# A change to a kernel

A Trainium2 kernel in raw Bass. Each change is traced through the code before it is run; then its result is given, and at the end why.

## The inputs

From the reference program:

~~~python
kernel_name = 'mk_prb_d1_jaxref_r4_9857e3'
_drawn_inputs = setup_inputs
def setup_inputs(seed: int=0):
    np.random.seed(seed)
    _w = jnp.asarray
    def _L0_attn_setup():
        import jax, jax.numpy as jnp
        import numpy as np
        import math
        DIM, NHEAD, WINDOW = (256, 16, 128)
        DK = DIM // NHEAD
        key = jax.random.key(seed)
        k1, k2, k3 = jax.random.split(key, 3)
        x = jax.random.normal(k1, (4, 512, DIM), dtype=jnp.float32)
        w_qkv = jax.random.normal(k2, (3 * DIM, DIM), dtype=jnp.float32) * (1.0 / math.sqrt(DIM))
        w_proj = jax.random.normal(k3, (DIM, DIM), dtype=jnp.float32) * (1.0 / math.sqrt(DIM))
        return {'x': x, 'w_qkv': w_qkv, 'w_proj': w_proj}
    _L0_attn_in = _L0_attn_setup()
    def _L0_ffn_setup():
        import jax, jax.numpy as jnp
        import numpy as np
        B, S, H, I, E, K = (2, 128, 256, 128, 64, 8)
        key = jax.random.key(seed)
        ks = jax.random.split(key, 8)
        return {'hidden_states': jax.random.normal(ks[0], (B, S, H), dtype=jnp.float32), 'router_w': jax.random.normal(ks[1], (H, E), dtype=jnp.float32) * 0.02, 'shared_gate_w': jax.random.normal(ks[2], (H, I), dtype=jnp.float32) * 0.02, 'shared_up_w': jax.random.normal(ks[3], (H, I), dtype=jnp.float32) * 0.02, 'shared_down_w': jax.random.normal(ks[4], (I, H), dtype=jnp.float32) * 0.02, 'expert_gate_k': jax.random.normal(ks[5], (E, H, I), dtype=jnp.float32) * 0.02, 'expert_up_k': jax.random.normal(ks[6], (E, H, I), dtype=jnp.float32) * 0.02, 'expert_down_k': jax.random.normal(ks[7], (E, I, H), dtype=jnp.float32) * 0.02}
    _L0_ffn_in = _L0_ffn_setup()
    _d = {'L0_attn_x': _L0_attn_in['x'], 'L0_attn_w_qkv': _L0_attn_in['w_qkv'], 'L0_attn_w_proj': _L0_attn_in['w_proj'], 'L0_ffn_router_w': _L0_ffn_in['router_w'], 'L0_ffn_shared_gate_w': _L0_ffn_in['shared_gate_w'], 'L0_ffn_shared_up_w': _L0_ffn_in['shared_up_w'], 'L0_ffn_shared_down_w': _L0_ffn_in['shared_down_w'], 'L0_ffn_expert_gate_k': _L0_ffn_in['expert_gate_k'], 'L0_ffn_expert_up_k': _L0_ffn_in['expert_up_k'], 'L0_ffn_expert_down_k': _L0_ffn_in['expert_down_k']}
    _x0 = _d['L0_attn_x']
    _d['L0_attn_x'] = jax.random.normal(jax.random.fold_in(jax.random.key(seed), 1), (4, 1024, 256), dtype=_x0.dtype)
    del _x0
    return _d
def setup_inputs(seed=0):
    import zlib
    import numpy as np
    out = dict(_drawn_inputs(seed))
    spreads = {}
    factors = {'L0_ffn_router_w': 8.0,
     'L0_ffn_shared_gate_w': 4.846,
     'L0_ffn_shared_up_w': 4.784,
     'L0_ffn_shared_down_w': 4.809,
     'L0_ffn_expert_gate_k': 8.0,
     'L0_ffn_expert_up_k': 8.0,
     'L0_ffn_expert_down_k': 8.0}
    for name, (base, spread) in spreads.items():
        noise = np.random.default_rng([zlib.crc32(name.encode()), seed]).standard_normal(out[name].shape)
        drawn = base * np.exp(spread * noise) if base else spread * noise
        out[name] = jnp.asarray(drawn.astype(out[name].dtype))
    for name, factor in factors.items():
        out[name] = (out[name] * factor).astype(out[name].dtype)
    return out
~~~

## The kernel

This version passes the check below. Parts that the changes do not touch are left out, as marked.

~~~python
from contextlib import ExitStack
from itertools import count
import numpy as np
import concourse.bass as bass
from concourse import mybir
F32 = mybir.dt.float32
BF16 = mybir.dt.bfloat16
I32 = mybir.dt.int32
ALU = mybir.AluOpType
ACT = mybir.ActivationFunctionType
AX = mybir.AxisListType
P = 128
B, T, D = 4, 1024, 256
NTOK = B * T
NTILE = NTOK // P
NH, DK = 16, 16
TT = T // P
NE, K, I = 64, 8, 128
# ... lines 19 to 21 left out
CH = 512
# ... lines 23 to 26 left out
KS = 6 * DK
KM = KS + 2
NU = B * NH
HG = 4
NG = NU // HG
# ... lines 32 to 36 left out
NACC = 4
XR = 16
WR = 8
MB = 3
E_F, AT_F, LOAD_F, SRC_F = range(4)
NFIELD = 4
NEW_BIT, PLACE_BIT = 7, 8
class Chain:
    def __init__(self, engine, semaphore, base=0):
        self.engine, self.semaphore, self.base, self.n = engine, semaphore, base, 0
    def done(self, instruction):
        instruction.then_inc(self.semaphore, 1)
        self.n += 1
    def wait(self):
        self.engine.wait_ge(self.semaphore, self.base + self.n)
def project(nc, ctx, x, w_qk, w_vr, c_f32, c_ids, keep):
    qk_d, rows_d, slots_d, meta_d, acc_d = keep["dram"]
    ident, cb, v_sb, meta, idx8, zeros, banks, fill_done = keep["sbuf"]
    before, ones_b = cb[:, P:2 * P], cb[:, 2 * P:3 * P]
    def sb(name, shape, dt=F32):
        return ctx.enter_context(nc.sbuf_tensor(name, shape, dt))
    def sem(name):
        return ctx.enter_context(nc.semaphore(name))
# ... lines 60 to 100 left out
    with nc.Block() as block:
        @block.sync
        def _(sp):
            def load(c, j):
                sp.dma_start(xin[:, j, :, :], x[bass.ds(c * TPC, TPC), :, :].rearrange("n p c -> p n c")
                             ).then_inc(x_in[j], 16)
# ... lines 107 to 114 left out
            def step(c, b, j, last):
# ... lines 116 to 118 left out
                for o in range(4):
                    sp.wait_ge(lo_ready, c * 4 + o + 3)
                    dst = qk_d[:, bass.ds(b * D + (o % 2) * P, P), o // 2, j * CH:(j + 1) * CH
                               ].rearrange("s p t -> p s t")
                    for first, n, part in SLOTS[o // 2]:
                        src = parts[:, j, o, part:part + 1, :].to_broadcast([P, n, CH]) if o < 2 else \
                            parts[:, j, o, part:part + n, :]
                        sp.dma_start(dst[:, first:first + n, :], src).then_inc(parts_out[j], 16)
# ... lines 127 to 135 left out
        def _(act):
            def copy_xT(c, j):
                act.wait_ge(turned, c + 2)
                nc.scalar.copy(xT[:, j, :, :], keep["psum"][:, 0:2, :]).then_inc(xT_ready, 1)
            def step(c, b, j, last):
# ... lines 141 to 148 left out
                for o in range(5):
# ... lines 150 to 153 left out
                    if o > 0:
                        act.wait_ge(rest_ready, c * 4 + o + 2)
                        nc.scalar.copy(parts[:, j, o - 1, 1, :], rest[:, (o - 1) % 2, :]).then_inc(mid_ready, 1)
# ... lines 157 to 188 left out
        def _(dve):
# ... lines 190 to 222 left out
            def normalise(c, b, j):
                dve.wait_ge(dve_a, c * VN + VN)
                dve.wait_ge(xn_copied, c + 1)
                if not (isinstance(c, int) and c == 0):
                    dve.wait_ge(turned, c)
                for t in range(TPC):
                    done = nc.vector.tensor_scalar(xn[:, j, t, :], xin[:, j, t, :], small[:, 5, t:t + 1],
                                                   small[:, 9, t:t + 1], ALU.subtract, ALU.mult)
                done.then_inc(xn_ready, 1)
# ... lines 232 to 260 left out
            def count(c):
# ... lines 262 to 266 left out
                nc.vector.tensor_tensor(base[:, bass.ds(c + 1, 1), :], base[:, bass.ds(c, 1), :],
                                        banks[7][:, 0:NE].unsqueeze(1), ALU.add).then_inc(dve_c, 1)
# ... lines 269 to 288 left out
            nc.vector.tensor_copy(ident[:, :], consts[:, 0:P]).then_inc(consts_ready, 1)
# ... lines 290 to 300 left out
        def _(pe):
# ... lines 302 to 308 left out
            def count(c):
# ... lines 310 to 313 left out
                nc.tensor.matmul(banks[6][:, 0:TPC * NE], before, tiles(TPC), start=True, stop=False,
                                 skip_group_check=True)
# ... lines 316 to 349 left out
def end_routing(nc, dve, chain, keep, last_ready, slots_ready, meta_ready):
    consts, chosen, base, slot, blk, blk_i, junk, top8, cols, meta_c = keep["routing"]
    idx8, blk_table = keep["sbuf"][4], keep["fill"][1]
# ... lines 353 to 371 left out
    chain.done(nc.vector.tensor_tensor(mine, mine, starts.unsqueeze(1).to_broadcast([P, NTILE, NE]), ALU.add))
# ... lines 373 to 375 left out
    for n in range(NTILE):
# ... lines 377 to 379 left out
    for c in range(MB):
        for f, of, col in ((0, one, c), (1, some, c), (2, some, MB + c)):
            chain.done(nc.vector.scalar_tensor_tensor(
                junk[:, :], ends, consts[:, 6 * P + col:6 * P + col + 1], of, ALU.is_le, ALU.mult,
                accum_out=cols[:, f, c:c + 1]))
# ... lines 385 to 408 left out
    chain.done(nc.vector.tensor_tensor(meta_c[:, LOAD_F, :], cols[:, 3, :], cols[:, 5, :], ALU.add))
    chain.wait()
    dve.sem_inc(meta_ready, 1)
def attend(nc, ctx, keep, onorm, x, w_proj, res, wp, m_in):
    qk_d, rows_d, slots_d, meta_d, acc_d = keep["dram"]
    ident, cb, v_sb, meta, idx8, zeros, banks, fill_done = keep["sbuf"]
    template, blk_table = keep["fill"]
    ident_b, mask_prev, mask_next = (cb[:, k * P:(k + 1) * P] for k in (0, 3, 4))
    def sb(name, shape, dt=F32):
        return ctx.enter_context(nc.sbuf_tensor(name, shape, dt))
    def sem(name):
        return ctx.enter_context(nc.semaphore(name))
# ... lines 421 to 445 stand in the diff
    s2_ready, p_ready, pv_done, o_read = sem("s2_ready"), sem("p_ready"), sem("pv_done"), sem("o_read")
    rows_in, scattered = sems("rows_in", RR), sems("scattered", RR)
    dve_tick, mask_ready, dve_r = sem("dve_tick"), sem("mask_ready"), sem("dve_r")
    last_ready, slots_ready, meta_ready, meta_out, meta_in = (
        sem("last_ready"), sem("slots_ready"), sem("meta_ready"), sem("meta_out"), sem("meta_in"))
# ... lines 451 to 504 stand in the diff
            sp.wait_ge(meta_in, 16)
        @block.tensor
        def _(pe):
            def masks(bank, i, n):
                if i > 0:
                    last = nc.tensor.matmul(banks[bank][:, 0:P], ident_b, mask_prev, start=False,
                                            stop=(i == TT - 1), skip_group_check=True)
                if i < TT - 1:
# ... lines 513 to 618 stand in the diff
            nc.vector.memset(va[:, :, :, DK:DK + 1], 1.0).then_inc(va_const, 1)
            nc.vector.tensor_copy(mask_q[:, 0:P], mask_prev).then_inc(mask_ready, 1)
# ... lines 621 to 688 stand in the diff
                last_regs, any_regs = ([pool.alloc_register(f"{name}{8 * i + k}") for k in range(8)]
                                       for name in ("last_block", "any_block"))
                pool.load(last_regs, blk_table[0:1, 0, 8 * i:8 * i + 8])
                pool.load(any_regs, blk_table[0:1, 1, 8 * i:8 * i + 8])
                for k in range(8):
                    at = bass.RuntimeValue.of_register_unchecked(last_regs[k], min_val=0, max_val=NB_ROUTED - 1)
                    some = bass.RuntimeValue.of_register_unchecked(any_regs[k], min_val=0, max_val=1)
                    pool.dma_start(slots_d[bass.ds(at * P, P), :], template[:, :], cond=some).then_inc(filled, 16)
            def load(i, j):
                if not is_first(i) or j >= RR:
                    pool.wait_ge(scattered[j % RR], i * (16 * K) + (16 * K) * (j // RR))
                    pool.sem_inc(pool_tick, 1)
                pool.dma_start(row_ring[:, j % RR, :], rows_d[bass.ds(i * (RR * P) + j * P, P), :]
                               ).then_inc(rows_in[j % RR], 16)
            def scatter(i, j):
                pool.wait_ge(rows_in[j], i * 16 + 16)
                pool.sem_inc(pool_tick, 1)
                nc.gpsimd.tensor_copy(idx_ring[:, j, :].unsqueeze(1), idx8[:, bass.ds(i * RR + j, 1), :]
                                      ).then_inc(idx_ready, 1)
                pool.wait_ge(idx_ready, i * RR + (j + 1))
                pool.sem_inc(pool_tick, 1)
                for k in range(K):
                    nc.gpsimd.indirect_dma_start(
                        out=slots_d, out_offset=bass.IndirectOffsetOnAxis(ap=idx_ring[:, j, k:k + 1], axis=0),
                        in_=row_ring[:, j, :], in_offset=None).then_inc(scattered[j], 16)
            def step(i, last):
                for j in range(RR):
# ... lines 716 to 722 stand in the diff
            for i in range(NE // 8):
                fill(i)
            pool.wait_ge(slots_ready, 1)
            pool.wait_ge(fill_done, 16)
            pool.wait_ge(filled, 16 * NE)
            step(0, False)
            with pool.Fori(1, NTILE // RR - 1) as i:
                step(i, False)
            step(NTILE // RR - 1, True)
            for j in range(RR):
                pool.wait_ge(scattered[j], 16 * K * (NTILE // RR))
def merge(nc, ctx, keep, onorm, res, wp, m_in, loads):
    ident, banks = keep["sbuf"][0], keep["sbuf"][6]
    def sb(name, shape, dt=F32):
        return ctx.enter_context(nc.sbuf_tensor(name, shape, dt))
    def sem(name):
        return ctx.enter_context(nc.semaphore(name))
# ... lines 740 to 744 left out
    with nc.Block() as block:
        @block.sync
        def _(sp):
            loads["half"](sp, 0, 0)
        @block.gpsimd
        def _(pool):
            pool.sem_inc(turned, 2)
            with pool.Fori(0, B) as b:
                for t in range(TT):
                    pool.wait_ge(turned, b * TT + t + 1)
                    pool.sem_inc(tick, 1)
                    src = onorm[:, bass.ds(b * (4 * TT), 4 * TT), :].rearrange("p (g t) c -> p g t c", g=4)[:, :, t, :]
# ... lines 757 to 759 left out
        def _(pe):
            def turn(b, t):
                pe.wait_ge(turned_read, b * TT + t)
                pe.wait_ge(stage_ready, b * TT + t + 1)
                for h in range(2):
                    last = nc.tensor.transpose(banks[t % 2][:, h * P:(h + 1) * P],
                                               stage[:, t % 2, h * P:(h + 1) * P], ident[:, :])
# ... lines 767 to 779 left out
            pe.wait_ge(m_in, 16 * (1 + HG))
            pe.wait_ge(stage_ready, 1)
            for h in range(2):
                last = nc.tensor.transpose(banks[0][:, h * P:(h + 1) * P], stage[:, 0, h * P:(h + 1) * P], ident[:, :])
            last.then_inc(turned, 1)
            with pe.Fori(0, B - 1) as b:
# ... lines 786 to 797 left out
        def _(dve):
            dve.sem_inc(proj_read, 2)
            dve.wait_ge(m_in, 16 * (1 + HG))
# ... lines 801 to 805 left out
def expert_loads(nc, ctx, keep, w_exp):
# ... lines 807 to 809 left out
    x_in = [ctx.enter_context(nc.semaphore(f"xb_in{i}")) for i in range(XR)]
    w_in = [ctx.enter_context(nc.semaphore(f"wb_in{i}")) for i in range(WR)]
    acc_free, y_ready = ctx.enter_context(nc.semaphore("acc_free")), ctx.enter_context(nc.semaphore("y_ready"))
# ... lines 813 to 817 left out
    def half(sp, i, h):
        first = isinstance(i, int) and i == 0
        src = fields(sp, 8, i, 8 * h, SRC_F, EMPTY)
        load = fields(sp, 8, i, 8 * h, LOAD_F, (WR << PLACE_BIT) - 1)
        for k in range(8):
            r = 8 * h + k
            if not first:
                sp.wait_ge(acc_free, i * XR + (r - XR + NACC + 1))
            sp.dma_start(xb[:, r, :], slots_d[bass.ds(src[k] * P, P), :]).then_inc(x_in[r], 16)
# ... lines 827 to 830 left out
            sp.dma_start(wb[:, bass.ds(place * WCOLS, WCOLS)],
                         w_exp[bass.ds(expert, 1), :, :].rearrange("e p n -> p (e n)"),
                         cond=(load[k] >> NEW_BIT) & 1).then_inc(w_in[r % WR], 16)
    return {"xb": xb, "wb": wb, "x_in": x_in, "w_in": w_in, "acc_free": acc_free, "y_ready": y_ready,
            "fields": fields, "half": half}
def experts(nc, ctx, keep, loads, w_exp):
    qk_d, rows_d, slots_d, meta_d, acc_d = keep["dram"]
    ident, cb, v_sb, meta, idx8, zeros, banks, fill_done = keep["sbuf"]
    def sb(name, shape, dt=F32):
        return ctx.enter_context(nc.sbuf_tensor(name, shape, dt))
    def sem(name):
        return ctx.enter_context(nc.semaphore(name))
    def sems(name, n):
        return [sem(f"{name}{i}") for i in range(n)]
# ... lines 845 to 853 left out
    added = sems("added", NACC)
# ... lines 855 to 862 left out
    def exists(i, r):
        return not (isinstance(i, int) and i == LAST) or r < XR
    def every(engine, step):
        step(0)
        with engine.Fori(1, LAST) as i:
            step(i)
        step(LAST)
    with nc.Block() as block:
# ... lines 871 to 877 left out
            def step(i):
                for h in range(XR // 8):
                    if not first(i) or h > 0:
                        loads["half"](sp, i, h)
                    if isinstance(i, int):
                        load_shared((2 if i == LAST else 0) + h)
# ... lines 884 to 887 left out
        def _(pe):
# ... lines 889 to 904 left out
            def turn_a(i, r):
                pe.wait_ge(act_ready, i * XR + r + 1)
                nc.tensor.transpose(banks[PA + r % 2][:, 0:P], a_sb[:, r % 2, :], ident[:, :]).then_inc(pa_ready, 1)
# ... lines 908 to 913 left out
            def step(i):
                for r in range(XR):
                    k = r % 8
                    if k == 0:
                        at = fields(pe, 10 if exists(i, r + 9) else 8, i, r, AT_F, (WR - 1) * WCOLS)
                    if exists(i, r + 3):
                        turn_x(i, r + 3)
                    if exists(i, r + 2):
                        gate_up(i, r + 2, at[k + 2])
                    if exists(i, r + 1):
                        turn_a(i, r + 1)
                    down(i, r, at[k])
# ... lines 926 to 946 left out
            def step(i):
                for r in range(XR):
                    if exists(i, r + 3):
                        copy_x(i, r + 3)
                    if exists(i, r + 2):
                        silu(i, r + 2)
# ... lines 953 to 959 left out
        def _(dve):
# ... lines 961 to 973 left out
            def step(i):
                for r in range(XR):
                    k = r % 8
                    if k == 0:
                        e = fields(dve, 10 if exists(i, r + 9) else 8, i, r, E_F, NE - 1)
                    if exists(i, r + 1):
                        copy_a(i, r + 1)
                    if exists(i, r + 2):
                        product(i, r + 2, e[k + 2])
                    dve.wait_ge(acc_free, i * XR + r + 1)
                    dve.wait_ge(y_ready, i * XR + r + 1)
                    nc.vector.tensor_copy(ys[:, r % NACC, :], banks[Y + r % 2][:, 0:D]).then_inc(ys_ready, 1)
# ... lines 986 to 991 left out
        def _(pool):
            def step(i):
                for r in range(XR):
                    if not first(i) or r >= NACC:
                        pool.wait_ge(added[r % NACC], i * (16 * XR // NACC) + 16 * (r // NACC))
                    pool.sem_inc(acc_free, 1)
                    pool.wait_ge(ys_ready, i * XR + r + 1)
                    pool.sem_inc(tick, 1)
                    nc.gpsimd.indirect_dma_start(
                        out=acc_d[r % NACC],
                        out_offset=bass.IndirectOffsetOnAxis(ap=xb[:, r, ID_COL:ROW].bitcast(I32), axis=0),
                        in_=ys[:, r % NACC, :], in_offset=None, compute_op=ALU.add).then_inc(added[r % NACC], 16)
            every(pool, step)
            for r in range(NACC):
                pool.wait_ge(added[r], 16 * (NB_ROUTED // NACC))
def finish(nc, ctx, keep, res, out):
    qk_d, rows_d, slots_d, meta_d, acc_d = keep["dram"]
    ident, banks = keep["sbuf"][0], keep["sbuf"][6]
    def sb(name, shape, dt=F32):
        return ctx.enter_context(nc.sbuf_tensor(name, shape, dt))
    def sem(name):
        return ctx.enter_context(nc.semaphore(name))
    def sems(name, n):
        return [sem(f"{name}{i}") for i in range(n)]
# ... lines 1016 to 1025 left out
    x_placed, acc_in = sem("x_placed"), sems("acc_in", S // 2)
# ... lines 1027 to 1035 left out
    def exists(q, t):
        return (t >= 0 or not first(q)) and (t < S or not (isinstance(q, int) and q == NQ - 1))
    def every(engine, step):
        step(0)
        with engine.Fori(1, NQ - 1) as q:
            step(q)
        step(NQ - 1)
    with nc.Block() as block:
        @block.sync
        def _(sp):
            def load(q, j):
                for k in range(NACC):
                    sp.dma_start(acc[:, j, k, :, :], acc_d[k][bass.ds(q * (S * P) + j * (2 * P), 2 * P), :]
                                 .rearrange("(n p) c -> p n c", p=P)).then_inc(acc_in[j], 16)
# ... lines 1050 to 1056 left out
        def _(pe):
# ... lines 1058 to 1073 left out
            def turn_a(q, t):
# ... lines 1075 to 1077 left out
                nc.tensor.transpose(banks[PA + t % 2][:, 0:P], a_sb[:, t % 2, :], ident[:, :]).then_inc(pa_ready, 1)
# ... lines 1079 to 1084 left out
            def step(q):
                for t in range(S):
                    if exists(q, t + 2):
                        turn_x(q, t + 2)
                    if exists(q, t + 1):
                        gate_up(q, t + 1)
                    turn_a(q, t)
                    if exists(q, t - 1):
                        down(q, t - 1)
# ... lines 1094 to 1100 left out
        def _(act):
# ... lines 1102 to 1117 left out
            def step(q):
                for t in range(S):
                    if exists(q, t + 2):
                        copy_x(q, t + 2)
                    if exists(q, t + 1):
                        silu(q, t + 1)
                    if t % 2 == 1 and exists(q, t - 2):
                        store(q, t // 2 - 1)
            def store(q, j):
                act.wait_ge(sum_ready, q * (S // 2) + (j + 1))
                act.dma_start(out[bass.ds(q * S + 2 * j, 2), :, :].rearrange("n p c -> p n c"),
                              res[:, bass.ds(q * S + 2 * j, 2), :]).then_inc(stored, 16)
# ... lines 1130 to 1137 left out
            act.wait_ge(stored, 16 * (NTILE // 2))
        @block.gpsimd
        def _(pool):
            with pool.Fori(0, NQ) as q:
                for j in range(S // 2):
                    pool.wait_ge(acc_in[j], q * (16 * NACC) + 16 * NACC)
# ... lines 1144 to 1146 left out
        def _(dve):
# ... lines 1148 to 1158 left out
            def add_y(q, t):
                j = t // 2
                dve.wait_ge(acc_in[j], q * (16 * NACC) + 16 * NACC)
# ... lines 1162 to 1175 left out
            def step(q):
                for t in range(S):
                    copy_a(q, t)
                    if exists(q, t + 1):
                        product(q, t + 1)
                    if exists(q, t - 1):
                        add_y(q, t - 1) if t > 0 else add_y_before(q)
                    if t % 2 == 0 and exists(q, t - 2):
                        add_pair(q, t // 2 - 1)
# ... lines 1185 to 1194 left out
def build(nc, x, w_qk, w_vr, w_proj, w_exp, c_f32, c_ids, out):
    with ExitStack() as ctx:
        def sb(name, shape, dt=F32):
            return ctx.enter_context(nc.sbuf_tensor(name, shape, dt))
        def dram(name, shape, dt=F32):
            return nc.dram_tensor(name, shape, dt, kind="Internal").ap()
        psum = ctx.enter_context(nc.psum_tensor("psum", [P, 8, 512], F32))
        keep = {
# ... lines 1203 to 1212 left out
            "sbuf": (sb("ident", [P, P]), sb("consts_bf16", [P, 5 * P], BF16), sb("v_sb", [P, NU, TT, DK]),
                     sb("block_table_row", [1, NFIELD, MB * P], I32), sb("slots_of_tokens", [P, NTILE, K], I32),
                     sb("zeros", [P, 1024]), [psum[:, i, :] for i in range(8)],
                     ctx.enter_context(nc.semaphore("fill_done"))),
# ... lines 1217 to 1219 left out
        res, wp = sb("res", [P, NTILE, D]), sb("wp", [P, 2, D])
        m_in = ctx.enter_context(nc.semaphore("m_in"))
        with ExitStack() as inner:
            onorm = inner.enter_context(nc.sbuf_tensor("onorm", [P, NG * TT, HG * DK], F32))
# ... lines 1224 to 1275 left out
~~~

## The check

Each version is built for the chip and then run in the instruction-level simulator with its race detector on. The run must end, and the outputs must be finite and agree with the reference within bounds. A version can fail by a data race, a semaphore race, a deadlock, NaN or inf, wrong values, a read of memory that it has not written, or a refusal by the build. The simulator fills memory that was never written with NaN and refuses most reads of bytes that still belong to an earlier tile.

## Change 1, to the kernel above

~~~diff
--- before.py
+++ after.py
@@ -421,25 +421,26 @@
     def sems(name, n):
         return [sem(f"{name}{i}") for i in range(n)]
     RR = 4
-    qk = sb("qk", [KM, HG, 2, T], BF16)
-    qT, kT = qk[:, :, 0, :], qk[:, :, 1, :]
+    LA = TT + 1
+    HT = TT // 2
+    HTOK = HT * P
+    qk = sb("qk", [KM, 2, HG, 2, T], BF16)
     va = sb("va", [P, HG, TT, 32])
     mask_q = sb("mask_q", [P, 3 * P])
     masked = sb("masked", [P, 2, 3 * P])
-    nmax = sb("nmax", [P, HG, TT])
-    nmax_b = sb("nmax_b", [P, HG, 2, TT], BF16)
-    nmaxT = sb("nmaxT", [2 * TT, HG, P], BF16)
-    pT = sb("pT", [P, 4, 3 * P])
+    nmax = sb("nmax", [P, 2, HG, HT])
+    nmax_b = sb("nmax_b", [P, 2, 2, HG, HT], BF16)
+    nmaxT = sb("nmaxT", [2 * HG * HT, 2, P], BF16)
+    pT = sb("pT", [P, 2 * HG, 3 * P])
     oT = sb("oT", [P, T])
-    rec = sb("rec", [P, TT // 2, HG])
+    rec = sb("rec", [P, HT, HG])
     row_ring = sb("row_ring", [P, RR, ROW])
     idx_ring = sb("idx_ring", [P, RR, K], I32)
     S1, S2, OB = 0, 3, 5
     misc = banks[7]
     misc_b = misc.bitcast(BF16)
-    both_o = keep["psum"][:, OB:OB + 2, :]
     va_const, va_ready = sem("va_const"), sem("va_ready")
-    qk_in, nrow_in = sems("qk_in", HG), sems("nrow_in", HG)
+    qk_in, nrow_in = [sems("qk_in_a", 2), sems("qk_in_b", 2)], sems("nrow_in", 2)
     s1_ready, s1_free = sem("s1_ready"), sem("s1_free")
     hi_done, nmax_ready, misc_ready, misc_free, rec_ready = (
         sem("hi_done"), sem("nmax_ready"), sem("misc_ready"), sem("misc_free"), sem("rec_ready"))
@@ -451,54 +452,82 @@
     idx_ready, pool_tick, cleared, filled = sem("idx_ready"), sem("pool_tick"), sem("cleared"), sem("filled")
     def is_first(g):
         return isinstance(g, int) and g == 0
-    def maxima_write(g, hh):
-        return 1 + hh if is_first(g) else g * 6 - 1 + (0, 2, 4, 5)[hh]
-    def outputs_write(g, half):
-        return g * 6 - 1 + (1, 3)[half]
+    def reach(engine, semaphore, value):
+        if not isinstance(value, int) or value > 0:
+            engine.wait_ge(semaphore, value)
     def window(i):
         return max(i - 1, 0), min(i + 2, TT)
+    def q_ahead(g, j):
+        ahead, i = divmod(j + LA, TT)
+        return None if isinstance(g, int) and g + ahead >= NG else (ahead, i)
+    def outputs_write(g, half):
+        return g * 4 + half - (2 if isinstance(g, int) and g == NG else 0)
+    def maxima_write(g, half):
+        return g * 4 + 2 + half
+    def every(engine, group):
+        for q in range(2):
+            group(0, q)
+        with engine.Fori(1, NG // 2 - 1) as b:
+            for q in range(2):
+                group(b, q)
+        for q in range(2):
+            group(NG // 2 - 1, q)
     with nc.Block() as block:
         @block.sync
         def _(sp):
-            def load(u, hh):
-                sp.dma_start(qk[0:KS, hh, :, :].rearrange("p s t -> p (s t)"),
-                             qk_d[:, bass.ds(u * DK, DK), :, :].rearrange("n d s t -> n d (s t)")
-                             ).then_inc(qk_in[hh], 16)
-            def maxima(hh, write):
+            def load(g, q, half):
+                for hh in range(HG):
+                    sp.dma_start(qk[0:KS, q, hh, :, half * HTOK:(half + 1) * HTOK],
+                                 qk_d[:, bass.ds(g * (HG * DK) + hh * DK, DK), :, half * HTOK:(half + 1) * HTOK]
+                                 .rearrange("n d s t -> n d s t")).then_inc(qk_in[q][half], 16)
+            def maxima(q, half, write):
                 sp.wait_ge(misc_free, write + 1)
-                sp.dma_start(qT[KS:KM, hh, :].rearrange("s (t q) -> s t q", t=TT), nmaxT[:, hh, :]
-                             ).then_inc(nrow_in[hh], 16)
+                for hh in range(HG):
+                    for s in range(2):
+                        sp.dma_start(qk[KS + s:KS + s + 1, q, hh, 0, half * HTOK:(half + 1) * HTOK],
+                                     nmaxT[s * HG * HT + hh * HT:s * HG * HT + (hh + 1) * HT, half, :]
+                                     ).then_inc(nrow_in[half], 16)
             def clear(g, k):
                 sp.dma_start(acc_d[k][bass.ds(g * (NTOK // NG), NTOK // NG), :].rearrange("(p n) c -> p (n c)", p=P),
                              zeros[:, 0:NTOK // NG * D // P]).then_inc(cleared, 16)
-            def group(g, last):
-                for hh in range(HG):
-                    if not (last and hh > 0):
-                        if not is_first(g) or hh > 0:
-                            sp.wait_ge(s2_ready, g * (HG * TT) + hh * TT)
-                        load(g * HG + hh + 3, (hh + 3) % HG)
-                    if not (last and hh == HG - 1):
-                        maxima((hh + 1) % HG, maxima_write(g, hh))
-                    clear(g, hh)
-                    if last:
-                        n = NTILE // HG
-                        sp.dma_start(res[:, hh * n:(hh + 1) * n, :],
-                                     x[hh * n:(hh + 1) * n, :, :].rearrange("n p c -> p n c")).then_inc(m_in, 16)
-            for hh in range(3):
-                load(hh, hh)
+            def group(b, q):
+                g = b * 2 + q
+                if not is_first(g):
+                    if not (isinstance(g, int) and g == NG - 1):
+                        sp.wait_ge(s2_ready, g * (HG * TT))
+                        load(g + 1, 1 - q, 1)
+                    maxima(q, 1, g * 4 - 1)
+                for k in range(NACC):
+                    clear(g, k)
+                if q_ahead(g, 0) is not None:
+                    maxima(1 - q, 0, maxima_write(g, 0))
+                if not (isinstance(g, int) and g >= NG - 2):
+                    sp.wait_ge(s2_ready, g * (HG * TT) + HG * (HT + 1))
+                    load(g + 2, q, 0)
+            load(0, 0, 0)
+            load(0, 0, 1)
+            load(1, 1, 0)
+            load(1, 1, 1)
             sp.dma_start(slots_d[EMPTY * P:(EMPTY + 1) * P, :], template[:, :]).then_inc(fill_done, 16)
-            maxima(0, 0)
-            group(0, False)
-            group(1, False)
+            maxima(0, 0, 0)
+            maxima(0, 1, 1)
+            group(0, 0)
+            group(0, 1)
             sp.wait_ge(meta_ready, 1)
             sp.dma_start(meta_d.rearrange("f (c p) -> p f c", p=P), keep["routing"][9][:, :, :],
                          allow_slow_non_contiguous=True).then_inc(meta_out, 16)
-            with sp.Fori(2, NG - 1) as g:
-                group(g, False)
+            with sp.Fori(1, NG // 2 - 1) as b:
+                for q in range(2):
+                    group(b, q)
             sp.wait_ge(meta_out, 16)
             sp.dma_start(meta[:, :, :], meta_d.unsqueeze(0)).then_inc(meta_in, 16)
             sp.dma_start(wp[:, :, :], w_proj).then_inc(m_in, 16)
-            group(NG - 1, True)
+            group(NG // 2 - 1, 0)
+            for k in range(HG):
+                n = NTILE // HG
+                sp.dma_start(res[:, k * n:(k + 1) * n, :],
+                             x[k * n:(k + 1) * n, :, :].rearrange("n p c -> p n c")).then_inc(m_in, 16)
+            group(NG // 2 - 1, 1)
             for k in range(NACC):
                 sp.dma_start(acc_d[k][NTOK:NTOK + P, :], zeros[:, 0:D]).then_inc(cleared, 16)
             sp.wait_ge(cleared, 16 * (NG + 1) * NACC)
@@ -513,106 +542,143 @@
                     last = nc.tensor.matmul(banks[bank][:, n - P:n], ident_b, mask_next, start=False, stop=True,
                                             skip_group_check=True)
                 return last
-            def scores_q(g, ahead, i):
-                hh, n = ahead % HG, ahead * TT + i
+            def scores_q(g, q, i, hh):
                 lo, hi = window(i)
-                back = {0: 2, 1: 2, 2: 5}.get(i, 3)
-                if not is_first(g) or n >= back:
-                    pe.wait_ge(s1_free, g * (HG * TT) + (n - back + 1))
-                nc.tensor.matmul(banks[S1 + i % 3][:, 0:(hi - lo) * P], qT[0:KS, hh, i * P:(i + 1) * P],
-                                 kT[0:KS, hh, lo * P:hi * P], start=True, stop=True).then_inc(s1_ready, 1)
-            def scores_k(g, hh, j):
+                m = i * HG + hh
+                back = {0: 2, 1: 2, 2: 5}.get(m, 3)
+                reach(pe, s1_free, g * (HG * TT) + (m - back + 1))
+                nc.tensor.matmul(banks[S1 + m % 3][:, 0:(hi - lo) * P], qk[0:KS, q, hh, 0, i * P:(i + 1) * P],
+                                 qk[0:KS, q, hh, 1, lo * P:hi * P], start=True, stop=True).then_inc(s1_ready, 1)
+            def scores_k(g, q, j, hh):
                 lo, hi = window(j)
-                if not is_first(g) or hh > 0 or j > 1:
-                    pe.wait_ge(p_ready, g * (HG * TT) + (hh * TT + j - 1))
-                nc.tensor.matmul(banks[S2 + j % 2][:, 0:(hi - lo) * P], kT[0:KM, hh, j * P:(j + 1) * P],
-                                 qT[0:KM, hh, lo * P:hi * P], start=True, stop=False, skip_group_check=True)
-                masks(S2 + j % 2, j, (hi - lo) * P).then_inc(s2_ready, 1)
-            def values(g, n):
-                hh, j = n // TT % HG, n % TT
+                reach(pe, p_ready, g * (HG * TT) + (j * HG + hh - 1))
+                nc.tensor.matmul(banks[S2 + hh % 2][:, 0:(hi - lo) * P], qk[0:KM, q, hh, 1, j * P:(j + 1) * P],
+                                 qk[0:KM, q, hh, 0, lo * P:hi * P], start=True, stop=False, skip_group_check=True)
+                masks(S2 + hh % 2, j, (hi - lo) * P).then_inc(s2_ready, 1)
+            def values(g, j, part):
                 lo, hi = window(j)
-                pe.wait_ge(p_ready, g * (HG * TT) + (n + 1))
-                for bank in range(2):
-                    a, b = max(lo, 4 * bank), min(hi, 4 * bank + 4)
+                cut = HT if lo < HT < hi else lo + 2
+                a, b = ((lo, cut), (cut, hi))[part]
+                for hh in range(HG):
                     if a < b:
+                        bank = a // HT
                         last = nc.tensor.matmul(
-                            banks[OB + bank][32 * hh:32 * hh + 32, (a - 4 * bank) * P:(b - 4 * bank) * P],
-                            va[:, hh, j, :], pT[:, j % 4, (a - lo) * P:(b - lo) * P],
-                            start=(j == (0, 3)[bank]), stop=(j == (4, 7)[bank]), skip_group_check=True)
-                last.then_inc(pv_done, 1)
-            def turn_maxima(g, ahead, write):
-                pe.wait_ge(nmax_ready, g * HG + (ahead + 1))
-                if not (isinstance(write, int) and write == 0):
-                    pe.wait_ge(misc_free, write)
-                nc.tensor.transpose(misc_b[0:2 * TT, 0:P],
-                                    nmax_b[:, ahead % HG, :, :].rearrange("p s t -> p (s t)"),
+                            banks[OB + bank][32 * hh:32 * hh + 32, (a - HT * bank) * P:(b - HT * bank) * P],
+                            va[:, hh, j, :], pT[:, (j % 2) * HG + hh, (a - lo) * P:(b - lo) * P],
+                            start=(part == 0 and j == 0) or (part == 1 and j == 3),
+                            stop=(part, j) in ((0, 4), (0, 7)), skip_group_check=True)
+                if part == 1 or b == hi:
+                    if part == 0 or a < b:
+                        last.then_inc(pv_done, 1)
+            def turn_maxima(done, half, write):
+                pe.wait_ge(nmax_ready, done)
+                reach(pe, misc_free, write)
+                nc.tensor.transpose(misc_b[0:2 * HG * HT, 0:P],
+                                    nmax_b[:, half, :, :, :].rearrange("p s h t -> p (s h t)"),
                                     ident_b).then_inc(misc_ready, 1)
             def turn_outputs(g, half):
-                pe.wait_ge(o_read, g)
-                pe.wait_ge(misc_free, outputs_write(g, half))
-                for t in range(4):
+                pe.wait_ge(o_read, g * 2 + (half + 1))
+                pe.wait_ge(misc_free, outputs_write(g + 1, half))
+                for t in range(HT):
                     last = nc.tensor.transpose(misc[:, t * P:(t + 1) * P],
-                                               oT[:, (4 * half + t) * P:(4 * half + t + 1) * P], ident[:, :])
+                                               oT[:, (HT * half + t) * P:(HT * half + t + 1) * P], ident[:, :])
                 last.then_inc(misc_ready, 1)
-            def group(g, last):
+            def before_values(g, j):
+                pe.wait_ge(p_ready, g * (HG * TT) + HG * (j + 1))
+                if j == 0:
+                    pe.wait_ge(va_ready, g * 2 + 1)
+                    reach(pe, o_read, g * 2 - 1)
+                if j == 3:
+                    reach(pe, o_read, g * 2)
+                if j == HT:
+                    pe.wait_ge(va_ready, g * 2 + 2)
+            def step(b, q, j):
+                g = b * 2 + q
+                ahead = q_ahead(g, j)
+                if j == 0:
+                    pe.wait_ge(nrow_in[0], g * (16 * 2 * HG) + 16 * 2 * HG)
+                if j == 3:
+                    pe.wait_ge(nrow_in[1], g * (16 * 2 * HG) + 16 * 2 * HG)
+                if ahead is not None:
+                    gq, i = g + ahead[0], ahead[1]
+                    carry, qq = divmod(q + ahead[0], 2)
+                    if i in (0, 3):
+                        pe.wait_ge(qk_in[qq][i // 3], (b + carry) * (16 * HG) + 16 * HG)
+                before = (g, j - 1) if j > 0 else (g - 1, TT - 1)
+                exists = j > 0 or not is_first(g)
+                for pair in range(2):
+                    for hh in (2 * pair, 2 * pair + 1):
+                        scores_k(g, q, j, hh)
+                        if ahead is not None:
+                            scores_q(gq, qq, i, hh)
+                    if exists:
+                        if pair == 0:
+                            before_values(*before)
+                        values(*before, pair)
+                if j == 0 and not is_first(g):
+                    turn_outputs(g - 1, 0)
+                if j == 2 and not is_first(g):
+                    turn_outputs(g - 1, 1)
+                if j == 4 and q_ahead(g, 0) is not None:
+                    turn_maxima(g * 2 + 3, 0, maxima_write(g, 0))
+                if j == 7 and q_ahead(g, 0) is not None:
+                    turn_maxima(g * 2 + 4, 1, maxima_write(g, 1))
+            def group(b, q):
+                g = b * 2 + q
+                for j in range(TT):
+                    step(b, q, j)
+            for f in range(LA):
+                g, i = divmod(f, TT)
+                if i in (0, 3):
+                    pe.wait_ge(qk_in[g][i // 3], 16 * HG)
                 for hh in range(HG):
-                    pe.wait_ge(va_ready, g * HG + (hh + 1))
-                    pe.wait_ge(nrow_in[hh], g * 16 + 16)
-                    for j in range(TT):
-                        scores_k(g, hh, j)
-                        if j == 1 and not (last and hh == HG - 1):
-                            turn_maxima(g, hh + 1, maxima_write(g, hh))
-                        if j == 2 and hh == 0 and not is_first(g):
-                            pe.wait_ge(o_read, g)
-                        if hh * TT + j > 1 or not is_first(g):
-                            values(g, hh * TT + j - 2)
-                        if not (last and hh > 1):
-                            if j == 0:
-                                pe.wait_ge(qk_in[(hh + 2) % HG], g * 16 + (16 if hh < 2 else 32))
-                            scores_q(g, hh + 2, j)
-                        if j == 4 and hh < 2 and not is_first(g):
-                            turn_outputs(g, hh)
-            for hh in range(2):
-                pe.wait_ge(qk_in[hh], 16)
-                for i in range(TT):
-                    scores_q(0, hh, i)
+                    scores_q(g, g, i, hh)
             pe.wait_ge(va_const, 3)
-            turn_maxima(0, 0, 0)
-            group(0, False)
-            with pe.Fori(1, NG - 1) as g:
-                group(g, False)
-            group(NG - 1, True)
-            for n in range(HG * TT - 2, HG * TT):
-                values(NG - 1, n)
+            turn_maxima(1, 0, 0)
+            turn_maxima(2, 1, 1)
+            every(pe, group)
+            before_values(NG - 1, TT - 1)
+            values(NG - 1, TT - 1, 0)
             for half in range(2):
-                pe.wait_ge(o_read, NG)
-                pe.wait_ge(misc_free, NG * 6 - 2 + half)
-                for t in range(4):
-                    last = nc.tensor.transpose(misc[:, t * P:(t + 1) * P],
-                                               oT[:, (4 * half + t) * P:(4 * half + t + 1) * P], ident[:, :])
-                last.then_inc(misc_ready, 1)
+                turn_outputs(NG - 1, half)
         @block.scalar
         def _(act):
-            def group(g, last):
+            def exponentials(g, j, hh):
+                lo, hi = window(j)
+                if hh == 0:
+                    reach(act, pv_done, g * TT + (j - 1))
+                act.wait_ge(s2_ready, g * (HG * TT) + (j * HG + hh + 1))
+                nc.scalar.activation(pT[:, (j % 2) * HG + hh, 0:(hi - lo) * P], banks[S2 + hh % 2][:, 0:(hi - lo) * P],
+                                     ACT.Exp).then_inc(p_ready, 1)
+            def copy_values(g, half):
                 for hh in range(HG):
-                    for j in range(TT):
-                        lo, hi = window(j)
-                        n = hh * TT + j
-                        if not is_first(g) or n > 3:
-                            act.wait_ge(pv_done, g * (HG * TT) + (n - 3))
-                        act.wait_ge(s2_ready, g * (HG * TT) + (n + 1))
-                        nc.scalar.activation(pT[:, j % 4, 0:(hi - lo) * P], banks[S2 + j % 2][:, 0:(hi - lo) * P],
-                                             ACT.Exp).then_inc(p_ready, 1)
-                        if n == 1 and not is_first(g):
-                            copy_outputs(g)
-            def copy_outputs(g):
-                act.wait_ge(pv_done, g * (HG * TT))
-                nc.scalar.copy(oT.rearrange("p (b q) -> p b q", b=2), both_o).then_inc(o_read, 1)
-            group(0, False)
-            with act.Fori(1, NG - 1) as g:
-                group(g, False)
-            group(NG - 1, True)
-            copy_outputs(NG)
+                    last = nc.scalar.copy(va[:, hh, half * HT:(half + 1) * HT, 0:DK],
+                                          v_sb[:, bass.ds(g * HG + hh, 1), half * HT:(half + 1) * HT, :]
+                                          .rearrange("p o t d -> p (o t) d"))
+                last.then_inc(va_ready, 1)
+            def copy_outputs(g, half):
+                act.wait_ge(pv_done, g * TT + (HT + 1, TT)[half])
+                if not is_first(g):
+                    act.wait_ge(misc_ready, outputs_write(g, half) + 1)
+                nc.scalar.copy(oT[:, half * HTOK:(half + 1) * HTOK], banks[OB + half]).then_inc(o_read, 1)
+            def group(b, q):
+                g = b * 2 + q
+                for j in range(TT):
+                    for hh in range(HG):
+                        exponentials(g, j, hh)
+                        if hh == 1:
+                            if j == 1 and not is_first(g):
+                                copy_outputs(g - 1, 1)
+                                copy_values(g, 1)
+                            if j == 5 and not (isinstance(g, int) and g == NG - 1):
+                                act.wait_ge(pv_done, g * TT + HT)
+                                copy_values(g + 1, 0)
+                            if j == 6:
+                                copy_outputs(g, 0)
+            copy_values(0, 0)
+            copy_values(0, 1)
+            every(act, group)
+            copy_outputs(NG - 1, 1)
         @block.vector
         def _(dve):
             nc.vector.memset(va[:, :, :, DK + 1:32], 0.0).then_inc(va_const, 1)
@@ -621,68 +687,67 @@
             nc.vector.memset(mask_q[:, P:2 * P], 0.0).then_inc(mask_ready, 1)
             nc.vector.tensor_copy(mask_q[:, 2 * P:3 * P], mask_next).then_inc(mask_ready, 1)
             dve.wait_ge(mask_ready, 3)
-            def maxima(g, ahead, i):
-                hh = ahead % HG
+            def maxima(g, i, hh):
                 lo, hi = window(i)
-                dve.wait_ge(s1_ready, g * (HG * TT) + (ahead * TT + i + 1))
-                if not is_first(g) or ahead * TT + i > 1:
-                    dve.wait_ge(s1_free, g * (HG * TT) + (ahead * TT + i - 1))
+                m = i * HG + hh
+                dve.wait_ge(s1_ready, g * (HG * TT) + (m + 1))
+                reach(dve, s1_free, g * (HG * TT) + (m - 1))
                 dve.sem_inc(dve_tick, 1)
                 side = 0 if i > 0 else P
-                nc.vector.tensor_tensor_reduce(masked[:, i % 2, 0:(hi - lo) * P], banks[S1 + i % 3][:, 0:(hi - lo) * P],
+                nc.vector.tensor_tensor_reduce(masked[:, m % 2, 0:(hi - lo) * P], banks[S1 + m % 3][:, 0:(hi - lo) * P],
                                                mask_q[:, side:side + (hi - lo) * P], -1.0, -NEG, ALU.add, ALU.min,
-                                               accum_out=nmax[:, hh, i:i + 1]).then_inc(s1_free, 1)
-            def split_maxima(g, ahead):
-                hh = ahead % HG
-                dve.wait_ge(s1_free, g * (HG * TT) + (ahead * TT + TT))
-                nc.vector.tensor_copy(nmax_b[:, hh, 0, :], nmax[:, hh, :]).then_inc(hi_done, 1)
-                dve.wait_ge(hi_done, g * HG + (ahead + 1))
-                nc.vector.tensor_tensor(nmax_b[:, hh, 1, :], nmax[:, hh, :], nmax_b[:, hh, 0, :],
+                                               accum_out=nmax[:, i // HT, hh, i % HT:i % HT + 1]).then_inc(s1_free, 1)
+            def split_maxima(g, half):
+                dve.wait_ge(s1_free, g * (HG * TT) + (half + 1) * HG * HT)
+                nc.vector.tensor_copy(nmax_b[:, half, 0, :, :], nmax[:, half, :, :]).then_inc(hi_done, 1)
+                dve.wait_ge(hi_done, g * 2 + (half + 1))
+                nc.vector.tensor_tensor(nmax_b[:, half, 1, :, :], nmax[:, half, :, :], nmax_b[:, half, 0, :, :],
                                         ALU.subtract).then_inc(nmax_ready, 1)
-            def copy_maxima(hh, write):
+            def copy_maxima(g, half, write):
                 dve.wait_ge(misc_ready, write + 1)
-                nc.vector.tensor_copy(nmaxT[:, hh, :], misc_b[0:2 * TT, 0:P]).then_inc(misc_free, 1)
-            def copy_values(g, ahead):
-                nc.vector.tensor_copy(va[:, ahead % HG, :, 0:DK],
-                                      v_sb[:, bass.ds(g * HG + ahead, 1), :, :].rearrange("p o t d -> p (o t) d")
-                                      ).then_inc(va_ready, 1)
-            def normalise(g, half, write, done):
-                dve.wait_ge(misc_ready, write + 1)
-                o = misc.rearrange("p (t h c) -> p t h c", t=TT // 2, h=HG)
+                reach(dve, nrow_in[half], g * (16 * 2 * HG))
+                nc.vector.tensor_copy(nmaxT[:, half, :], misc_b[0:2 * HG * HT, 0:P]).then_inc(misc_free, 1)
+            def normalise(g, half):
+                dve.wait_ge(misc_ready, outputs_write(g + 1, half) + 1)
+                o = misc.rearrange("p (t h c) -> p t h c", t=HT, h=HG)
                 nc.vector.reciprocal(rec[:, :, :], o[:, :, :, DK]).then_inc(rec_ready, 1)
-                dve.wait_ge(rec_ready, done)
-                dst = onorm[:, bass.ds(g * TT + half * (TT // 2), TT // 2), :]
+                dve.wait_ge(rec_ready, g * 2 + (half + 1))
+                dst = onorm[:, bass.ds(g * TT + half * HT, HT), :]
                 nc.vector.tensor_tensor(dst.rearrange("p t (h d) -> p t h d", h=HG), o[:, :, :, 0:DK],
-                                        rec[:, :, :].unsqueeze(3).to_broadcast([P, TT // 2, HG, DK]),
+                                        rec[:, :, :].unsqueeze(3).to_broadcast([P, HT, HG, DK]),
                                         ALU.mult).then_inc(misc_free, 1)
-            def group(g, last):
+            def group(b, q):
+                g = b * 2 + q
+                for j in range(TT):
+                    ahead = q_ahead(g, j)
+                    for hh in range(HG):
+                        if ahead is not None:
+                            maxima(g + ahead[0], ahead[1], hh)
+                        if hh == 1:
+                            if j == 0 and not is_first(g):
+                                copy_maxima(g, 1, g * 4 - 1)
+                            if j == 1 and not is_first(g):
+                                normalise(g - 1, 0)
+                            if j == 3 and not is_first(g):
+                                normalise(g - 1, 1)
+                            if j == 5 and q_ahead(g, 0) is not None:
+                                copy_maxima(g + 1, 0, maxima_write(g, 0))
+                    if j == 2 and ahead is not None:
+                        split_maxima(g + 1, 0)
+                    if j == 6 and ahead is not None:
+                        split_maxima(g + 1, 1)
+            for f in range(LA):
+                g, i = divmod(f, TT)
                 for hh in range(HG):
-                    if not (last and hh == HG - 1):
-                        if not is_first(g) or hh == 3:
-                            dve.wait_ge(pv_done, g * (HG * TT) + (hh - 2) * TT)
-                        copy_values(g, hh + 1)
-                    for i in range(TT):
-                        if i == 1 and not (last and hh == HG - 1):
-                            copy_maxima((hh + 1) % HG, maxima_write(g, hh))
-                        if not (last and hh > 1):
-                            maxima(g, hh + 2, i)
-                        if i == 4 and hh < 2 and not is_first(g):
-                            normalise(g - 1, hh, outputs_write(g, hh), g * 2 - 1 + hh)
-                    if not (last and hh > 1):
-                        split_maxima(g, hh + 2)
-            copy_values(0, 0)
-            for hh in range(2):
-                for i in range(TT):
-                    maxima(0, hh, i)
-                split_maxima(0, hh)
-            copy_maxima(0, 0)
+                    maxima(g, i, hh)
+                if f % HT == HT - 1:
+                    split_maxima(0, f // HT)
+            copy_maxima(0, 0, 0)
+            copy_maxima(0, 1, 1)
             end_routing(nc, dve, Chain(dve, dve_r), keep, last_ready, slots_ready, meta_ready)
-            group(0, False)
-            with dve.Fori(1, NG - 1) as g:
-                group(g, False)
-            group(NG - 1, True)
+            every(dve, group)
             for half in range(2):
-                normalise(NG - 1, half, NG * 6 - 2 + half, NG * 2 - 1 + half)
+                normalise(NG - 1, half)
         @block.gpsimd
         def _(pool):
             def fill(i):
@@ -716,7 +781,7 @@
                     if not last or j + 2 < RR:
                         load(i, j + 2)
                     scatter(i, j)
-            nc.gpsimd.memset(kT[KS:KM, :, :], 1.0).then_inc(va_const, 1)
+            nc.gpsimd.memset(qk[KS:KM, :, :, 1, :], 1.0).then_inc(va_const, 1)
             for j in range(2):
                 load(0, j)
             pool.wait_ge(last_ready, 1)
~~~

### Trace

1. Hunks in order.
- Declarations: `qk` becomes `[KM, 2, HG, 2, T]`; `nmax`, `nmax_b` and `nmaxT` are split by half; `pT` has 8 slots; `qk_in` is two by two and `nrow_in` has two.
- Helpers: `reach`, `q_ahead`, new write numbers, `every` over group pairs.
- SP: half loads, row DMAs for the maxima, clears, and `res` loads moved before the last group.
- PE: the order becomes block j outside and head inside; `values` has two parts; turns move.
- ACT: exponentials, plus `va` copies (formerly on DVE) and half output copies.
- DVE: maxima, splits, copies and normalise are reindexed.
- Pool: the memset covers rows 96 and 97 of both buffers.

2. Score banks 0 to 2. `m = i * HG + hh`, 32 per group, bank `m % 3`. For m=0 the previous user of bank 0 is m=30, two back. For m=1 it is m=31, two back. For m=2 it is m=29, five back. Then it is three back. The table `{0: 2, 1: 2, 2: 5}` matches. At group 1, m=0, the wait is 32-1=31, so m=30 has been read. `masked[m % 2]` waits for m-1 completions, which covers m-2.

3. Does the lookahead agree across engines? `divmod(j + 9, 8)` gives (1,1) at j=0, (1,7) at j=6 and (2,0) at j=7. The prologue f=0..8 covers group 0 and block 0 of group 1. At g=14, j=7 it yields `None`, and for g=15 always. PE and DVE use the same function, so `s1_ready` and `s1_free` stay in step.

4. Loads of `qk`. `load(g + 2, q, 0)` waits for `s2_ready >= 32g+20`, so blocks 0 to 4 are done. Block 4 is the last reader of q tile 3, and block 5 reads tiles 4 to 6. `load(g + 1, 1 - q, 1)` waits for 32g, all of group g-1. PE needs half 1 first at i=3, since i=2 reads tiles 1 to 3, and waits there. Counts: each buffer half gains 64 per use. The wait is `(b + carry) * 64 + 64`; q=1 with ahead 1 gives carry 1 and buffer 0, correct. A later load cannot meet an earlier wait, because it follows scores issued after that wait.

5. Misc bank numbering. Group 0 has writes 0 and 1 (prologue), then 2 and 3. Group 1 has outputs 4 and 5, maxima 6 and 7. Group 15 has outputs 60 and 61, and the tail has 64-2=62 and 63. DVE order is `g*4-1` at j=0, outputs at j=1 and j=3, and `g*4+2` at j=5. PE writes at the ends of j=0, 2, 4 and 7. Each PE wait `misc_free >= write` has its producer earlier in DVE order, and every DVE wait has its turn already issued in PE order. No cycle appears.

6. Maxima rows. `nmax_b` flattens to row s*16+hh*4+t, and the DMA takes rows `s*16+hh*4` to +4, which matches. Each half receives 8 DMAs, 128 counts. PE waits at j=0 for half 0 and at j=3 for half 1; block 2 reads q tiles 1 to 3, so tile 4 is first read at j=3. `nmaxT` is rewritten only after `nrow_in[half] >= 128g`, so the DMAs of group g-1 have landed. Splits occur at i=3 and i=7, with `hi_done` at 2g+1 and 2g+2. In the prologue, maxima(1,0) overwrites `nmax` half 0 after split(0,0) read it on the same engine; the later `hi_done >= 2` wait lies between them and the Vector queue is strict FIFO.

7. `values` by hand.
- j=0: (0,2) and empty, increment in part 0.
- j=1: (0,2), (2,3).
- j=2: (1,3), (3,4).
- j=3: (2,4), (4,5).
- j=4: (3,4), (4,6).
- j=5: (4,6), (6,7).
- j=6: (5,7), (7,8).
- j=7: (6,8) and empty, increment in part 0.

One increment per block results, so `pv_done` is 8 per group. Bank 5 starts at j=0 part 0 and bank 6 at j=3 part 1. The Trainium skill (PSUM) states that `first_mm` clears the bank for the quadrants written, and later writes overwrite where the bit is clear. Each head has its own quadrant, so tiles 2, 3 and 5 to 7 overwrite on first touch. The final call needs only part 0 of j=7, and it is made.

8. ACT. `pT[(j % 2) * HG + hh]` is rewritten after `pv_done >= 8g+j-1`, values of j-2. The score bank `hh % 2` waits for `p_ready` n-1. Copy of output half 0 waits for 8g+5, after j=4, the last writer of bank 5; half 1 waits for 8g+8. PE restarts bank 5 at `o_read >= 2g-1` and bank 6 at 2g. `oT` reuse waits for the previous turn: at g=1 half 0, `misc_ready >= 5`, which is write 4. The `va` half 0 copy waits for 8g+4, and half 1 follows the 8g wait. Counts 2g+1 and 2g+2 match PE. Could ACT at j=5 block PE? Values of j=3 are issued in PE step 4, already past.

9. SP order. `m_in` still receives 1+4 DMAs. Clears total 16*17*4. `meta_ready` is waited on after pair 0; DVE runs `end_routing` before its groups and does not wait for SP there. SP reaches group 2's half 1 DMA afterwards without a cycle.

10. Build questions. `qk` grows by 16 KiB and `pT` by 6 KiB; routing sizes are left out, so the total cannot be formed. The load source is written with four dimensions, [6,16,2,512], against [96,2,512]; the old one merged `(s t)`. The maxima DMA pairs [1,512] with [4,128]. The `va` source groups a size-1 axis with half of the t axis. The Trainium skill does not say that the builder refuses these. The element counts match and no partition step is hidden in a later SBUF dimension. The memset starts at partition 96 and no load touches its rows.

11. Weighing. The riskiest new access is the half-0 reload of `qk` under a running group, closed by `HG * (HT + 1)` on `s2_ready`. No count or span failed. What remains is a possible refusal, over the load written with four dimensions or over space. The forecast is a pass with that reservation.

Verdict before the run: it passes the check (chance of passing: 69 in 100).

### Result

The version passed the check. It also gave the right result on a Trainium2 chip.

## Why change 1 passed

A near version failed with a semaphore race:

~~~text
SemaphoreRace: SP (I-1517) increments semaphore 137:qk_in0 from 64 to 80 and is not ordered after PE (I-1855)'s wait for it >= 64, which can be met by SP (I-1509) (incremented it to 16), SP (I-1510) (incremented it to 32), SP (I-1511) (incremented it to 48), SP (I-1512) (incremented it to 64) and also by SP (I-1510) (incremented it to 32), SP (I-1511) (incremented it to 48), SP (I-1512) (incremented it to 64) and this update: on hardware the wait may pass after either.
~~~

From that version to this one (the hunks that bear on the fault; 6 others are left out):

~~~diff
--- before.py
+++ after.py
@@ -441,5 +441,5 @@
     misc_b = misc.bitcast(BF16)
     va_const, va_ready = sem("va_const"), sem("va_ready")
-    qk_in, nrow_in = sems("qk_in", 2), sems("nrow_in", 2)
+    qk_in, nrow_in = [sems("qk_in_a", 2), sems("qk_in_b", 2)], sems("nrow_in", 2)
     s1_ready, s1_free = sem("s1_ready"), sem("s1_free")
     hi_done, nmax_ready, misc_ready, misc_free, rec_ready = (
@@ -480,5 +480,5 @@
                     sp.dma_start(qk[0:KS, q, hh, :, half * HTOK:(half + 1) * HTOK],
                                  qk_d[:, bass.ds(g * (HG * DK) + hh * DK, DK), :, half * HTOK:(half + 1) * HTOK]
-                                 .rearrange("n d s t -> n d s t")).then_inc(qk_in[half], 16)
+                                 .rearrange("n d s t -> n d s t")).then_inc(qk_in[q][half], 16)
             def maxima(q, half, write):
                 sp.wait_ge(misc_free, write + 1)
@@ -600,9 +602,7 @@
                 if ahead is not None:
                     gq, i = g + ahead[0], ahead[1]
-                    qq = (q + ahead[0]) % 2
-                    if i == 0:
-                        pe.wait_ge(qk_in[0], gq * (16 * HG) + 16 * HG)
-                    if i == 3:
-                        pe.wait_ge(qk_in[1], gq * (16 * HG) + 16 * HG)
+                    carry, qq = divmod(q + ahead[0], 2)
+                    if i in (0, 3):
+                        pe.wait_ge(qk_in[qq][i // 3], (b + carry) * (16 * HG) + 16 * HG)
                 before = (g, j - 1) if j > 0 else (g - 1, TT - 1)
                 exists = j > 0 or not is_first(g)
@@ -624,13 +624,12 @@
                 if j == 7 and q_ahead(g, 0) is not None:
                     turn_maxima(g * 2 + 4, 1, maxima_write(g, 1))
-            def group(g, q):
+            def group(b, q):
+                g = b * 2 + q
                 for j in range(TT):
-                    step(g, q, j)
+                    step(b, q, j)
             for f in range(LA):
                 g, i = divmod(f, TT)
-                if i == 0:
-                    pe.wait_ge(qk_in[0], (g + 1) * 16 * HG)
-                if i == 3:
-                    pe.wait_ge(qk_in[1], (g + 1) * 16 * HG)
+                if i in (0, 3):
+                    pe.wait_ge(qk_in[g][i // 3], 16 * HG)
                 for hh in range(HG):
                     scores_q(g, g, i, hh)
@@ -663,5 +662,6 @@
                     act.wait_ge(misc_ready, outputs_write(g, half) + 1)
                 nc.scalar.copy(oT[:, half * HTOK:(half + 1) * HTOK], banks[OB + half]).then_inc(o_read, 1)
-            def group(g, q):
+            def group(b, q):
+                g = b * 2 + q
                 for j in range(TT):
                     for hh in range(HG):
~~~

The easiest place to break was the pair of load semaphores. SP's prologue issues `load(0, 0, 0)`, `load(0, 0, 1)`, `load(1, 1, 0)` and `load(1, 1, 1)` with no wait between them. Each call adds four increments of 16.

In the near version both groups' half-0 loads used `qk_in[half]`, so `qk_in0` could climb to 128 while PE waited for 64, meant as group 0's data. The message shows this: I-1509 to I-1512 reach 64, and I-1517, likely the first DMA of `load(1, 1, 0)`, is not ordered after PE's wait. Three increments of group 0 plus that one also make 64.

The passing line is `qk_in = [sems("qk_in_a", 2), sems("qk_in_b", 2)]`, incremented as `qk_in[q][half]`. A semaphore now serves one buffer half, and its next load is `load(g + 2, q, 0)` or `load(g + 1, 1 - q, 1)`, issued after an `s2_ready` wait that follows PE's wait for the earlier load. PE's value changes to `(b + carry) * (16 * HG) + 16 * HG`, which needs the pair index `b`.

The rule comes from the message; the Trainium skill's DMA page agrees, since DMAs in flight that share a semaphore can fill each other's counts. Six other hunks are not printed, and this message says nothing about them.

The trace in hindsight. The forecast was right. Step 4 decided it: it counts 64 per use of a buffer half, checks the carry, and closes with later loads following scores issued after the wait. It did not single out the four unguarded prologue loads, where separate semaphores are what protects. Step 8 is right in "half 1 follows the 8g wait": ACT reaches that copy after the wait for `pv_done >= 8g` inside `copy_outputs(g - 1, 1)`. Recounted: 32 scores per group, 128 per maxima half, outputs 62 and 63 at the tail, 16*17*4 clears all agree. Step 10 left open the space total, which rests on left-out lines, and the load written with four dimensions; the run settles both as accepted.

To carry over. When a change double-buffers loads, check for each semaphore whether a second load's increments can be issued before the consumer's wait for the first, especially in the prologue, where loads carry no reuse wait.
